# A change to a kernel

A Trainium2 kernel in Tile. Each change is traced through the code before it is run; then its result is given, and at the end why.

## The inputs

From the reference program:

~~~python
kernel_name = 'mk_xattn_ffn_d2_seqx_r4_2a03cb'
~~~

The reference program's inputs, by name, type and shape:

~~~text
x: float32 [4, 512, 512]
ctx_2048: float32 [4, 1024, 512]
mask_BxS2_bk0: bool [4, 1024]
L0_xattn_decay: float32 []
L0_xattn_W_in: float32 [512, 512]
L0_xattn_b_in: float32 [512]
L0_xattn_W_out: float32 [512, 512]
L0_xattn_b_out: float32 [512]
L0_xattn_gamma: float32 [512]
L0_xattn_beta: float32 [512]
L0_ffn_SU_ug: float32 [512]
L0_ffn_SU_dp: float32 [2048]
L0_ffn_Wscale_ug: float32 [4096]
L0_ffn_Wscale_dp: float32 [512]
L0_ffn_W_up: float32 [2048, 512]
L0_ffn_W_gate: float32 [2048, 512]
L0_ffn_W_down: float32 [512, 2048]
L1_ffn_gate_kernel: float32 [512, 32]
L1_ffn_gate_proj: float32 [32, 512, 192]
L1_ffn_up_proj: float32 [32, 512, 192]
L1_ffn_down_proj: float32 [32, 192, 512]
~~~

## The kernel

This version passes the check below. Parts that the changes do not touch are left out, as marked.

~~~python
import math
from contextlib import ExitStack
import concourse.bass as bass
import concourse.tile as tile
from concourse import mybir
from concourse.masks import make_identity, make_upper_triangular
from concourse._compat import with_exitstack
F32 = mybir.dt.float32
I32 = mybir.dt.int32
U8 = mybir.dt.uint8
AF = mybir.ActivationFunctionType
ALU = mybir.AluOpType
AX = mybir.AxisListType
PSUM = bass.MemoryType.PSUM
DRAM = bass.MemoryType.DRAM
P = 128
EPS = 1e-5
NEG = 1e30
TOP_K = 8
EARLY = 6
ER = 2
CUT = 11
FIXED = (
# ... lines 24 to 28 left out
SPARE = 1024
LW = 16
def most_extra(tokens: int, experts: int) -> int:
    pairs, least = tokens * TOP_K, min(t * q for t, q in FIXED)
    return max(
        min(m * -(-(tokens - least) // P), (pairs - m * least + m * (P - 1)) // P)
        for m in range(1, experts + 1)
    )
@with_exitstack
def kernel_body(
# ... lines 39 to 57 left out
    w_down_t: bass.AP,
    router: bass.AP,
    w_gu: bass.AP,
    w_dn: bass.AP,
    hadamard: bass.AP,
    out: bass.AP,
):
    nc = tc.nc
    B, S, D = x.shape
    M = cn.shape[1]
    FF = w_up_t.shape[1]
    E, MI, _ = w_dn.shape
    NT = B * S
    NTT = NT // P
    TPB = S // P
    DC = D // P
    MC = M // P
    FC = FF // P
    NX = most_extra(NT, E)
    LS = NT + 272
    BL = P * SPARE // LW
    IL = -(-(E * LS + P) // BL) * BL
    XW = D + E
    xf = x.rearrange("b s d -> (b s) d")
    of = out.rearrange("b s d -> (b s) d")
    const = ctx.enter_context(tc.tile_pool(name="const", bufs=1))
    small = ctx.enter_context(tc.tile_pool(name="small", bufs=8))
    big = ctx.enter_context(tc.tile_pool(name="big", bufs=1))
    layers = ctx.enter_context(ExitStack())
    lay = layers.enter_context(tc.tile_pool(name="lay", bufs=1))
    dram = ctx.enter_context(tc.tile_pool(name="dram", bufs=1, space=DRAM))
    xn_d = dram.tile([NT + SPARE, XW], F32, name="xn_d")
    xa_d = dram.tile([CUT * P + P, XW], F32, name="xa_d")
    il_d = dram.tile([IL, LW], I32, name="il_d")
    xe_d = dram.tile([1, NX], I32, name="xe_d")
    xi_d = dram.tile([P, NX], I32, name="xi_d")
    hot_d = dram.tile([NX, E], F32, name="hot_d")
    ident = const.tile([P, P], F32, name="ident")
    make_identity(nc, ident)
    ones = const.tile([P, P], F32, name="ones")
    nc.vector.memset(ones, 1.0)
    eps_t = const.tile([P, 1], F32, name="eps_t")
    nc.vector.memset(eps_t, EPS)
    x_sb = lay.tile([P, NTT, D], F32, name="x_sb")
    def blank_rows():
        room = x_sb[:, NTT - TPB :, :].rearrange("p t d -> p (t d)")
        zeros = room[:, :XW]
        nc.gpsimd.memset(zeros, 0.0)
        fill = room[:, SPARE : 2 * SPARE].bitcast(I32)
        some = SPARE // P
        nc.gpsimd.iota(
            fill.rearrange("p (n f w) -> p n f w", f=some, w=LW),
            pattern=[[0, SPARE // LW // some], [1, some], [0, LW]],
            base=NT,
            channel_multiplier=some,
        )
        for i in range(SPARE // P):
# ... lines 115 to 121 left out
    def load_x(b):
        return nc.sync.dma_start(
            out=x_sb[:, b * TPB : (b + 1) * TPB, :],
            in_=xf[b * S : (b + 1) * S, :].rearrange("(c p) d -> p c d", p=P),
        )
    def ln_stats(src):
        st = small.tile([P, 6], F32, tag="st", name="st")
        nc.vector.bn_stats(st, src)
        mv = small.tile([P, 2], F32, tag="mv", name="mv")
        nc.vector.bn_aggr(mv, st)
        sd = small.tile([P, 1], F32, tag="sd", name="sd")
        nc.scalar.activation(sd, mv[:, 1:2], AF.Sqrt, bias=eps_t)
        rstd = small.tile([P, 1], F32, tag="rstd", name="rstd")
        nc.vector.reciprocal(rstd, sd)
        nmr = small.tile([P, 1], F32, tag="nmr", name="nmr")
# ... lines 137 to 140 left out
    def normalize(dst, src):
        _, rstd, nmr = ln_stats(src)
        nc.scalar.activation(dst, src, AF.Identity, bias=nmr, scale=rstd)
    def transpose_to(ps_pool, src, dst):
        n = src.shape[1] // P
        ps = ps_pool.tile([P, 512], F32, tag="tr", name="tr")
        for c in range(n):
            nc.tensor.transpose(
                ps[:, c * P : (c + 1) * P], src[:, c * P : (c + 1) * P], ident
            )
        nc.scalar.copy(dst, ps[:, : n * P].rearrange("p (c t) -> p c t", t=P))
    with tc.tile_pool(name="ffw", bufs=1) as ffw, tc.tile_pool(
        name="fwork", bufs=2
    ) as fwork, tc.tile_pool(name="fh", bufs=4) as fh, tc.tile_pool(
        name="ps_dn", bufs=1, space=PSUM
    ) as ps_dn:
        zero = ctx.enter_context(ExitStack())
        f0 = zero.enter_context(tc.tile_pool(name="f0", bufs=1))
        ps_gu = zero.enter_context(tc.tile_pool(name="ps_gu", bufs=3, space=PSUM))
        ps_t0 = zero.enter_context(tc.tile_pool(name="ps_t0", bufs=1, space=PSUM))
        HS, HB = S // 2, TPB // 2
        def wide(i, n, w):
            return big.tile([P, n, w], F32, tag=f"big{i}", name=f"big{i}")
# ... lines 164 to 168 left out
        kp = ffw.tile([1, 1], F32, name="kp")
        nc.scalar.dma_start(out=kp, in_=decay)
        load_x(0)
        def load_cn(dst, b, c0, n):
            nc.sync.dma_start(
                out=dst,
                in_=cn[b, c0 * P : (c0 + n) * P, :].rearrange("(c p) d -> p c d", p=P),
            )
        def load_square(dst, w):
            nc.sync.dma_start(out=dst, in_=w.rearrange("(c p) e -> p c e", p=P))
# ... lines 179 to 184 left out
        b_in_t = f0.tile([B - 1, D], F32, name="b_in_t")
        nc.sync.dma_start(out=b_in_t, in_=b_in.partition_broadcast(B - 1))
        b_out_t = f0.tile([P, D], F32, name="b_out_t")
        nc.sync.dma_start(out=b_out_t, in_=b_out.partition_broadcast(P))
        gamma_t = ffw.tile([P, D], F32, name="gamma_t")
        nc.sync.dma_start(out=gamma_t, in_=gamma.partition_broadcast(P))
        su_t = ffw.tile([P, D], F32, name="su_t")
        nc.sync.dma_start(out=su_t, in_=su_ug.partition_broadcast(P))
        sud_t = ffw.tile([P, FC], F32, name="sud_t")
        nc.sync.dma_start(out=sud_t, in_=su_dp)
        wsu_t = ffw.tile([P, 2 * FC], F32, name="wsu_t")
        nc.sync.dma_start(out=wsu_t, in_=ws_ug)
        wgu = ffw.tile([P, 2, DC, FF], F32, name="wgu")
        wgt, wup = wgu[:, 0, :, :], wgu[:, 1, :, :]
        wdn = ffw.tile([P, FC, D], F32, name="wdn")
# ... lines 200 to 211 left out
        wsd_t = ffw.tile([P, D], F32, name="wsd_t")
        nc.sync.dma_start(out=wsd_t, in_=ws_dp.partition_broadcast(P))
        def rstd_of(sd):
            rstd = small.tile([P, 1], F32, tag="rstd", name="rstd")
            nc.vector.reciprocal(rstd, sd)
            return rstd
        def stats(src):
            st = small.tile([P, 6], F32, tag="st", name="st")
            nc.vector.bn_stats(st, src)
            mv = small.tile([P, 2], F32, tag="mv", name="mv")
            nc.vector.bn_aggr(mv, st)
            sd = small.tile([P, 1], F32, tag="sd", name="sd")
            nc.scalar.activation(sd, mv[:, 1:2], AF.Sqrt, bias=eps_t)
            return mv, sd
        def scaled(dst, src, mv, sd):
            rstd = rstd_of(sd)
            nmr = small.tile([P, 1], F32, tag="nmr", name="nmr")
            nc.vector.scalar_tensor_tensor(
                out=nmr, in0=mv[:, 0:1], scalar=-1.0, in1=rstd, op0=ALU.mult, op1=ALU.mult
            )
            nc.scalar.activation(dst, src, AF.Identity, bias=nmr, scale=rstd)
        xts, xhs, summ = {}, {}, {}
        def normal_rows(b, ts, ys, got=None):
            if got is None:
                got = {i: stats(x_sb[:, b * TPB + i, :]) for i in ts}
            for i in ts:
                xt = x_sb[:, b * TPB + i, :]
                scaled(ys[i], xt, *got[i])
                nc.gpsimd.tensor_add(xt, xt, beta_t)
        def rows_of(b, ts, ys, mul=None, ps_t=None):
            xs = {i: x_sb[:, b * TPB + i, :] for i in ts}
# ... lines 243 to 259 left out
            for i in ts:
                yield "DVE", 0.4, True, 1.0
                zs[i] = fwork.tile([P, D], F32, tag="z", name="z")
                scaled(zs[i], xs[i], *got[i])
            for i in ts:
                yield "DVE", 2.4, True, 0.3
                (mul or nc.gpsimd.tensor_mul)(zs[i], zs[i], su_t)
                s = fwork.tile([P, D], F32, tag="s", name="s", bufs=1)
                r = fwork.tile([P, D], F32, tag="r", name="r", bufs=1)
# ... lines 269 to 273 left out
        def half_transform(z, s, r):
            zv = z.rearrange("p (h l c) -> p h l c", h=2, l=2)
            sv = s.rearrange("p (h l c) -> p h l c", h=2, l=2)
            nc.vector.tensor_add(sv[:, :, 0, :], zv[:, :, 0, :], zv[:, :, 1, :])
            nc.vector.tensor_sub(sv[:, :, 1, :], zv[:, :, 0, :], zv[:, :, 1, :])
            H = D // 2
            nc.vector.tensor_add(r[:, :H], s[:, :H], s[:, H:])
            nc.vector.tensor_sub(r[:, H:], s[:, :H], s[:, H:])
        def prep_had(b, cols, ps_h=None):
            if b not in xhs:
                xhs[b] = wide(b % 2, DC, S)
            for c in range(DC):
                ps = (ps_h or ps_gu).tile([P, 512], F32, tag="gu", name="gu")
                n = cols.stop - cols.start
                nc.tensor.matmul(ps[:, :n], had, xts[b][:, c, cols], start=True, stop=True)
                nc.scalar.copy(xhs[b][:, c, cols], ps[:, :n])
        def gate_up(b, fc, cols, h, between=lambda: None):
            n = cols.stop - cols.start
            fs = bass.ts(fc, P)
            g = ps_gu.tile([P, 512], F32, tag="gu", name="gu")
            u = ps_gu.tile([P, 512], F32, tag="gu", name="gu")
# ... lines 295 to 302 left out
            sg = f0.tile([P, S], F32, tag="sg", name="sg", bufs=2)
# ... lines 304 to 310 left out
        def accumulators():
            return [
                ps_dn.tile([P, 512], F32, tag=f"dn{i}", name=f"dn{i}") for i in range(TPB)
            ]
        def down(acc, h, fc):
            for i, ps in enumerate(acc):
                nc.tensor.matmul(
                    ps[:, :D], h[:, i * P : (i + 1) * P], wdn[:, fc, :],
                    start=(fc == 0), stop=(fc == FC - 1),
                )
        def finish_rows(b, acc):
            for i, ps in enumerate(acc):
                xt = x_sb[:, b * TPB + i, :]
                y = fwork.tile([P, D], F32, tag="y", name="y")
                nc.vector.tensor_mul(y, ps[:, :D], wsd_t)
                nc.gpsimd.tensor_add(xt, xt, y)
        def prep_summary(b, ps_t=None):
            ps = (ps_t or ps_t0).tile([P, 512], F32, tag="tr", name="tr")
            nc.tensor.matmul(ps[:, :D], pick[:, b - 1, :], summary, start=True, stop=True)
            summ[b] = fwork.tile([P, D], F32, tag="summ", name="summ", bufs=1)
            nc.vector.tensor_copy(summ[b], ps[:, :D])
        class spread:
            def tile(*_, tag, name, n=iter(range(TPB))):
                return ps_dn.tile([P, 512], F32, tag=f"dn{next(n)}", name="tr")
        def to_columns(ps, row, n, rhs):
            w = rhs.shape[-1]
            for c in range(DC):
                nc.tensor.matmul(
                    ps[:, c * w : (c + 1) * w], row[:n, c * P : (c + 1) * P], rhs,
                    start=True, stop=True,
                )
        def product(ps, cols, wt):
            for c in range(DC):
                nc.tensor.matmul(
                    ps, cols[:, c, :], wt[:, c, :], start=(c == 0), stop=(c == DC - 1)
                )
        def with_b_in(dst, ps, n):
            nc.vector.scalar_tensor_tensor(
                out=dst, in0=b_in_t[:n, :], scalar=wbar[:n, :], in1=ps,
                op0=ALU.mult, op1=ALU.add,
            )
        HF = FC // 2
        tws = {}
        def block(b, k, t):
            return xhs[b][:, 2 * k : 2 * k + 2, t * HS : (t + 1) * HS]
        def block_sums(b):
            if b in tws:
                return
            tw = wide((b + 1) % 2, 4, S).rearrange("p i (k s) -> p i k s", s=HS)
            ts = [tw[:, i] for i in range(4)]
            nc.vector.tensor_sub(ts[0], block(b, 0, 1), block(b, 0, 0))
            nc.vector.tensor_sub(ts[2], block(b, 1, 1), block(b, 0, 1))
            nc.vector.tensor_sub(ts[1], block(b, 1, 1), ts[0])
            nc.vector.tensor_sub(ts[3], block(b, 1, 0), ts[1])
            tws[b] = ts
        sums = [None] * 4
        def weight(j, r, k):
            fs = bass.ts(r * HF + j, P)
            return wgu[:, :, 2 * k : 2 * k + 2, fs]
        def weight_sum(i, j):
            new = ffw.tile([P, 2, 2, P], F32, tag=f"s{i}", name=f"s{i}")
            op, a, c = (
                (nc.vector.tensor_add, weight(j, 1, 0), weight(j, 1, 1)),
                (nc.vector.tensor_sub, sums[0], weight(j, 0, 0)),
                (nc.vector.tensor_sub, weight(j, 0, 0), weight(j, 1, 0)),
                (nc.vector.tensor_sub, weight(j, 0, 1), sums[1]),
            )[i]
            op(new, a, c)
            sums[i] = new
        engines = {mybir.EngineType.PE, mybir.EngineType.DVE, mybir.EngineType.Activation}
        with tc.manual_schedule(engines=engines):
            nc.scalar.activation(kp, kp, AF.Sigmoid)
            beta_t = ffw.tile([P, D], F32, name="beta_t")
            nc.scalar.dma_start(out=beta_t, in_=beta.partition_broadcast(P))
            had = ffw.tile([P, P], F32, name="had")
# ... lines 386 to 389 left out
            while n < M:
# ... lines 391 to 396 left out
                if n < M:
                    k2 = small.tile([1, 1], F32, tag="k2", name="k2")
                    nc.vector.tensor_mul(k2, kp, kp)
                    kp = k2
            wps = ps_t0.tile([P, 512], F32, tag="tr", name="tr")
# ... lines 402 to 407 left out
            wcol = ffw.tile([P, MC], F32, name="wcol")
            nc.vector.tensor_copy(wcol, wps[:, :MC])
            wsum = small.tile([P, 1], F32, tag="wsum", name="wsum")
            nc.vector.reduce_sum(wsum, wcol, AX.X)
            got.update({i: stats(x_sb[:, i, :]) for i in range(2, TPB)})
            cps = ps_t0.tile([P, 512], F32, tag="tr", name="tr")
# ... lines 414 to 419 left out
            wbps = ps_gu.tile([P, 512], F32, tag="gu", name="gu")
            nc.tensor.matmul(wbps[:, 0:1], ones, wsum, start=True, stop=True)
            wbar = ffw.tile([P, 1], F32, name="wbar")
            nc.vector.tensor_copy(wbar, wbps[:, 0:1])
            row = fwork.tile([1, D], F32, tag="s", name="s", bufs=1)
            nc.vector.tensor_copy(row, cps[0:1, :D])
            cols = ps_t0.tile([P, 512], F32, tag="tr", name="tr")
            to_columns(cols, row, 1, ones[0:1, 0:1])
            csum = small.tile([P, DC, 1], F32, tag="csum", name="csum", bufs=1)
            nc.vector.tensor_copy(csum, cols[:, :DC].unsqueeze(2))
            sps = ps_gu.tile([P, 512], F32, tag="gu", name="gu")
            product(sps[0:1, :D], csum, win0)
            row = fwork.tile([1, D], F32, tag="r", name="r", bufs=1)
            with_b_in(row, sps[0:1, :D], 1)
            cols = ps_t0.tile([P, 512], F32, tag="tr", name="tr")
            to_columns(cols, row, 1, ones[0:1, :])
            stb = fwork.tile([P, DC, P], F32, tag="z", name="z")
            nc.vector.tensor_copy(stb, cols[:, : DC * P].rearrange("p (c m) -> p c m", m=P))
            sps = ps_gu.tile([P, 512], F32, tag="gu", name="gu")
            product(sps[:, :D], stb, room)
            summ[0] = fwork.tile([P, D], F32, tag="summ", name="summ", bufs=1)
            nc.vector.tensor_add(summ[0], sps[:, :D], b_out_t)
            def fold(cs):
                for c in cs:
                    ps = ps_gu.tile([P, 512], F32, tag="gu", name="gu")
                    nc.tensor.matmul(ps[:, :D], had, wdn[:, c, :], start=True, stop=True)
                    nc.scalar.copy(wdn[:, c, :], ps[:, :D])
# ... lines 447 to 457 left out
            pick = ffw.tile([B - 1, B - 1, P], F32, name="pick")
            one_of = f0.tile([P, B - 1, B - 1], F32, name="one_of")
# ... lines 460 to 465 left out
            def across():
                W = D // 4
# ... lines 468 to 479 left out
            summary = ffw.tile([B - 1, D], F32, name="summary")
            def other_summaries():
# ... lines 482 to 484 left out
                cps = ps_t0.tile([P, 512], F32, tag="tr", name="tr")
                for b in range(1, B):
                    acc = fwork.tile([P, D], F32, tag="y", name="y")
                    for c0 in range(0, MC, 2):
                        part = room[:, c0 % 4 : c0 % 4 + 2, :]
                        load_cn(part, b, c0, 2)
                        for c in range(2):
                            w = wcol[:, c0 + c : c0 + c + 1]
                            yield "DVE", 0.8, False, 0.3
                            if c0 + c == 0:
                                nc.vector.tensor_scalar_mul(acc, part[:, c, :], w)
                            else:
                                nc.vector.scalar_tensor_tensor(
                                    out=acc, in0=part[:, c, :], scalar=w, in1=acc,
# ... lines 499 to 505 left out
                row = fwork.tile([n, D], F32, tag="s", name="s", bufs=1)
                yield "DVE", 0.7, True, 0.3
                nc.vector.tensor_copy(row, cps[:n, :D])
                for wt in (load, room):
                    yield "PE", 1.0, True, 0.3
                    cols = ps_t0.tile([P, 512], F32, tag="tr", name="tr")
                    to_columns(cols, row, n, ident[:n, :n])
                    yield "DVE", 0.2, True, 0.3
                    csum = small.tile([P, DC, n], F32, tag="csum3", name="csum3", bufs=2)
# ... lines 515 to 518 left out
                    ps = ps_t0.tile([P, 512], F32, tag="tr", name="tr")
                    product(ps[:n, :D], csum, wt)
                    yield "DVE", 0.8, True, 0.3
                    if wt is load:
                        row = fwork.tile([n, D], F32, tag="r", name="r", bufs=1)
                        with_b_in(row, ps[:n, :D], n)
                    else:
                        nc.vector.tensor_add(summary, ps[:n, :D], b_out_t[:n, :])
                load_x(1)
                yield "PE", 0.9, True, 6.0
                prep_summary(1)
                y1 = [fwork.tile([P, D], F32, tag="y", name="y") for _ in range(2)] * 2
# ... lines 531 to 536 left out
            def other_half():
                yield from rows_of(0, range(HB, TPB), ys, nc.vector.tensor_mul)
                yield "PE", 1.8, True, 0.6
                prep_had(0, slice(HS, S))
                gen = other_summaries()
                works.append([gen, next(gen), 0.0])
            works = [[g, next(g), 0.0] for g in (other_half(), across())]
            pe = dve = 0.0
            UNIT = 4 * HS * 1.675e-3
            def run(units, to_evict):
# ... lines 547 to 550 left out
                while going:
                    going = False
                    for work in works:
                        gen, (engine, busy, needs, after), ready = work
                        if engine == "PE":
# ... lines 556 to 558 left out
                            work[2] = pe + after
                        else:
                            begins = max(dve, ready if needs else 0.0)
                            if begins > dve + 0.1 or begins + busy > pe + to_evict * UNIT + 1.2:
                                continue
# ... lines 564 to 569 left out
            def evicted():
                nonlocal dve
                dve = max(dve, pe + UNIT) + 0.5
# ... lines 573 to 577 left out
            def down_both(fc, after):
                down(acc[:HB], hid[:, fc, :], fc)
                run(1, 1 + after)
                down(acc[HB:], hs.pop(fc), fc)
                run(1, after)
            LATE = 4
            for fc in range(FC):
                if fc % 2 == 0:
                    h = fh.tile([P, S], F32, tag="h", name="h")
# ... lines 587 to 604 left out
        with tc.tile_pool(name="st", bufs=1) as st, tc.tile_pool(
            name="ps_q", bufs=1, space=PSUM
        ) as ps_q, tc.manual_schedule(engines=engines):
            class in_turn:
                n = 0
                def tile(*_, tag=None, name="q"):
                    i = in_turn.n % 4
                    in_turn.n += 1
                    return ps_q.tile([P, 512], F32, tag=f"q{i}", name=name)
            def products(b, j, among):
                ts = tws[b]
                def product(w, x):
                    q = in_turn.tile()
                    for m in range(2):
                        for k in range(2):
                            nc.tensor.matmul(
                                q[:, m * HS : (m + 1) * HS], w[:, m, k, :], x[:, k, :],
                                start=(k == 0), stop=(k == 1),
                            )
                    return q
                h = [fh.tile([P, S], F32, tag="h", name="h") for _ in range(2)]
                p1, u1, u2 = (
                    st.tile([P, 512], F32, tag=f"u{i}", name=f"u{i}") for i in range(3)
                )
                def gate(q, r):
                    fc = r * HF + j
                    sg = st.tile([P, HS], F32, tag="sg", name="sg", bufs=2)
                    nc.scalar.activation(
                        sg, q[:, :HS], AF.Silu, scale=wsu_t[:, FC + fc : FC + fc + 1]
                    )
                    return sg
                def up(q, r, t, sg):
                    fc = r * HF + j
                    nc.vector.scalar_tensor_tensor(
                        out=h[r][:, t * HS : (t + 1) * HS], in0=q[:, HS:],
                        scalar=wsu_t[:, fc : fc + 1], in1=sg, op0=ALU.mult, op1=ALU.mult,
                    )
# ... lines 642 to 671 left out
            def side(b):
                groups = [range(HB), range(HB, TPB)]
                got, gens = {}, {}
                def look(g):
                    got[g] = {i: stats(x_sb[:, b * TPB + i, :]) for i in groups[g]}
                def begin(g):
                    ys = [fwork.tile([P, D], F32, tag="y", name="y") for _ in range(2)] * 2
                    normal_rows(b, groups[g], ys, got[g])
                    gens[g] = rows_of(b, groups[g], ys, None, in_turn)
                    next(gens[g])
                def step(g, n=1):
                    for _ in range(n):
                        next(gens[g], None)
                def ready():
                    prep_had(b, slice(0, S), in_turn)
                    block_sums(b)
# ... lines 688 to 705 left out
            def down_of(work, among=lambda: None):
                b, j, h = work
                if j == 0:
                    accs[b] = accumulators()
                down(accs[b], h[0], j)
                among()
                down(accs[b], h[1], HF + j)
                if j == HF - 1:
                    finish_rows(b, accs.pop(b))
            for b in range(1, B):
# ... lines 716 to 722 left out
                for j in range(HF):
                    def at(place):
                        todo.get((j, place), lambda: None)()
                    h = products(b, j, lambda: at(0))
                    at(1)
                    if j == 0:
                        if work:
                            down_of(work)
                        at(2)
                    else:
                        down_of(work, lambda: at(2))
                    work = (b, j, h)
            down_of(work)
    route_p = ctx.enter_context(tc.tile_pool(name="route", bufs=1, side="right"))
    K = TOP_K
    upper = route_p.tile([P, P], F32, name="upper")
    make_upper_triangular(nc, upper, 1.0, diag=False)
    ie_i = route_p.tile([P, E], I32, name="ie_i")
    nc.gpsimd.iota(ie_i, pattern=[[1, E]], base=0, channel_multiplier=0)
    ie = route_p.tile([P, E], F32, name="ie")
    nc.vector.tensor_copy(ie, ie_i)
    first = route_p.tile([P, E], F32, name="first")
    nc.vector.tensor_scalar(
        out=first, in0=ie, scalar1=LS / P, scalar2=1.0 / P, op0=ALU.mult, op1=ALU.add
    )
    tok = route_p.tile([P, NTT], I32, name="tok")
    nc.gpsimd.iota(tok, pattern=[[P, NTT]], base=0, channel_multiplier=1)
    base1 = route_p.tile([P, E], F32, name="base1")
    nc.vector.tensor_scalar(
        out=base1, in0=ie, scalar1=float(LS), scalar2=1.0, op0=ALU.mult, op1=ALU.add
    )
    nc.vector.tensor_scalar_add(base1[:, :EARLY], base1[:, :EARLY], float(ER * P))
    early1 = route_p.tile([P, E], F32, name="early1")
    nc.vector.memset(early1, 0.0)
    nc.vector.tensor_copy(early1[:, :EARLY], base1[:, :EARLY])
    most = route_p.tile([P, E], F32, name="most")
    for r, (nt, q) in enumerate(FIXED):
        nc.gpsimd.memset(most[:, r : r + 1], float(nt * q))
    xr_all = route_p.tile([P, 4, XW], F32, name="xr")
    xrs = [xr_all[:, i, :] for i in range(4)]
    slots = route_p.tile([P, NTT * K], I32, name="slots")
    cnt = route_p.tile([P, E], F32, name="cnt")
    big3 = ctx.enter_context(tc.tile_pool(name="big3", bufs=1, side="right"))
    ew = ctx.enter_context(tc.tile_pool(name="ew", bufs=3, side="right"))
    def fetch(e):
        gu = ew.tile([P, DC, 2 * MI], F32, tag="gu", name="gu")
        d1 = ew.tile([P, D], F32, tag="d1", name="d1")
        d2 = ew.tile([P, D], F32, tag="d2", name="d2")
        one = bass.ds(e, 1)
        nc.sync.dma_start(out=gu, in_=w_gu[one].rearrange("e p c m -> p (e c) m"))
        nc.sync.dma_start(out=d1, in_=w_dn[one, 0:P, :].rearrange("e p d -> (e p) d"))
        nc.sync.dma_start(out=d2[M2:, :], in_=w_dn[one, P:, :].rearrange("e p d -> (e p) d"))
        return gu, d1, d2
    gathers = []
    def gather(xg, src, idx, rows):
        ins = nc.gpsimd.indirect_dma_start(
            out=xg,
            out_offset=None,
            in_=src[:, :],
            in_offset=bass.IndirectOffsetOnAxis(ap=idx, axis=0),
            bounds_check=rows - 1,
            oob_is_err=False,
        ).ins
        gathers.append(ins)
        return ins
    def read_lists(dst, src):
        ins = nc.sync.dma_start(out=dst, in_=src).ins
        for s in scatters:
            tc.add_manual_dep(
                ins, s.name,
                mybir.DependencyInfo(mybir.DependencyClass.Sync, mybir.DependencyReason.DATA),
                reason="lists written",
            )
    scatters, begun = [], []
    ps_t = ctx.enter_context(
        tc.tile_pool(name="ps_t", bufs=2, space=PSUM, reuse_waits="tile")
    )
    ps_o = ctx.enter_context(
        tc.tile_pool(name="ps_o", bufs=2, space=PSUM, reuse_waits="tile")
    )
    M2 = MI - P
    UP, LOW = slice(M2, P), slice(0, M2)
    early_p = ctx.enter_context(ExitStack())
    ee = early_p.enter_context(tc.tile_pool(name="ee", bufs=2, side="right"))
    with tc.tile_pool(name="ctx2", bufs=1) as ctx2, tc.tile_pool(
        name="aw", bufs=2
    ) as aw:
        aps_s = ctx.enter_context(ExitStack())
        ps_s = aps_s.enter_context(tc.tile_pool(name="ps_s", bufs=2, space=PSUM))
        router_t = aw.tile([P, DC, E], F32, tag="router", name="router_t", bufs=1)
        nc.sync.dma_start(out=router_t, in_=router.rearrange("(c p) e -> p c e", p=P))
        scale = 1.0 / math.sqrt(D)
        keys, values, biases, valids = {}, {}, {}, {}
        def load_ctx(b):
            def half_of(i, n, w):
                pool = ctx2 if b % 2 else big3 if i == 3 else big
                i = (2, 0, 1, 3)[i]
                return pool.tile([P, n, w], F32, tag=f"big{i}", name=f"big{i}")
            keys[b] = [half_of(i, DC, M // 2) for i in range(2)]
            values[b] = [half_of(2 + i, MC // 2, D) for i in range(2)]
            for h in range(2):
                half = bass.ts(h, M // 2)
                nc.sync.dma_start(
                    out=keys[b][h], in_=ct[b, :, half].rearrange("(c p) m -> p c m", p=P)
                )
            for h in range(2):
                half = bass.ts(h, M // 2)
                nc.sync.dma_start(
                    out=values[b][h], in_=cn[b, half, :].rearrange("(c p) d -> p c d", p=P)
                )
            mrow = aw.tile([P, M], U8, tag="mrow", name="mrow")
            nc.scalar.dma_start(out=mrow, in_=mask[b].partition_broadcast(P))
            biases[b] = aw.tile([P, M], F32, tag="mb", name="mb")
            nc.vector.tensor_scalar(
                out=biases[b], in0=mrow, scalar1=NEG, scalar2=-NEG, op0=ALU.mult, op1=ALU.add
            )
            valids[b] = aw.tile([P, 1], F32, tag="valid", name="valid")
            nc.vector.reduce_max(valids[b], mrow, AX.X)
        xns, probs, chosen = {}, {}, {}
        early, early_xg = [], {}
        run = first
        def norm_q(t):
            xns[t] = aw.tile([P, D], F32, tag="xq", name="xq")
            normalize(xns[t], x_sb[:, t, :])
        def scores(t):
            b = t // TPB
            qt = aw.tile([P, DC, P], F32, tag="qt", name="qt")
            transpose_to(ps_t, xns.pop(t), qt)
            ps = ps_s.tile([P, M], F32, tag="sc", name="sc")
            for h in range(2):
                for c in range(DC):
                    nc.tensor.matmul(
                        ps[:, bass.ts(h, M // 2)], qt[:, c, :], keys[b][h][:, c, :],
                        start=(c == 0), stop=(c == DC - 1),
                    )
            s = aw.tile([P, M], F32, tag="s", name="s", bufs=3)
            nc.vector.scalar_tensor_tensor(
                out=s, in0=ps, scalar=scale, in1=biases[b], op0=ALU.mult, op1=ALU.add
            )
            nmx = small.tile([P, 1], F32, tag="nmx", name="nmx")
            nc.vector.tensor_reduce(nmx, s, AX.X, ALU.max, negate=True)
            den = small.tile([P, 1], F32, tag="den", name="den")
            nc.scalar.activation(s, s, AF.Exp, bias=nmx, accum_out=den)
            rinv = small.tile([P, 1], F32, tag="rinv", name="rinv")
            nc.vector.reciprocal(rinv, den)
            nc.vector.tensor_mul(rinv, rinv, valids[b])
            probs[t] = (s, rinv)
        def readout(t, among=lambda: None):
            b = t // TPB
            s, rinv = probs.pop(t)
            pt = aw.tile([P, MC, P], F32, tag="pt", name="pt")
# ... lines 874 to 878 left out
            ps = ps_o.tile([P, 512], F32, tag="o", name="o")
# ... lines 880 to 893 left out
        def choose(t):
            xr = xrs[t % len(xrs)]
            rt = aw.tile([P, DC, P], F32, tag="rt", name="rt")
            transpose_to(ps_t, xr[:, :D], rt)
            yield
            ps = ps_o.tile([P, 512], F32, tag="o", name="o")
            for c in range(DC):
                nc.tensor.matmul(
                    ps[:, :E], rt[:, c, :], router_t[:, c, :], start=(c == 0), stop=(c == DC - 1)
                )
            lg = aw.tile([P, E], F32, tag="lg", name="lg")
            nc.vector.tensor_copy(lg, ps[:, :E])
            top = small.tile([P, K], F32, tag="top", name="top")
            nc.vector.max(top, lg)
            nmx = small.tile([P, 1], F32, tag="nmt", name="nmt")
            nc.vector.tensor_scalar_mul(nmx, top[:, 0:1], -1.0)
            ex = aw.tile([P, E], F32, tag="ex", name="ex")
            nc.scalar.activation(ex, lg, AF.Exp, bias=nmx)
            sel = aw.tile([P, E], F32, tag="sel", name="sel", bufs=3)
            nc.vector.match_replace(sel, top, lg, -3.0e38)
            nc.vector.tensor_single_scalar(sel, sel, -2.9e38, ALU.is_lt)
            den = small.tile([P, 1], F32, tag="dent", name="dent")
# ... lines 916 to 924 left out
        def place_rows(t):
            nonlocal run
            sel = chosen.pop(t)
            ps = ps_o.tile([P, 512], F32, tag="o", name="o")
            nc.tensor.matmul(ps[:, :E], upper, sel, start=True, stop=False)
            nc.tensor.matmul(ps[:, :E], ones, run, start=False, stop=True)
            nxt = aw.tile([P, E], F32, tag="run", name="run")
            nc.vector.tensor_add(nxt, run, sel)
            run = nxt
            val = aw.tile([P, E], F32, tag="val", name="val")
            nc.vector.tensor_mul(val, ps[:, :E], sel)
            slot1 = small.tile([P, K], F32, tag="slot1", name="slot1")
            nc.vector.max(slot1, val)
            nc.vector.tensor_scalar_add(slots[:, t * K : (t + 1) * K], slot1, -1.0)
            entry = aw.tile([P, LW], I32, tag="entry", name="entry")
            nc.vector.tensor_copy(entry, tok[:, t : t + 1].to_broadcast([P, LW]))
            for k in range(K):
                j = t * K + k
                ins = nc.gpsimd.indirect_dma_start(
                    out=il_d[:, :],
                    out_offset=bass.IndirectOffsetOnAxis(ap=slots[:, j : j + 1], axis=0),
                    in_=entry,
                    in_offset=None,
                    bounds_check=IL - 1,
                    oob_is_err=False,
                ).ins
                if scatters:
                    tc.declare_no_dep(ins, group="rows", reason="rows of different pairs")
                tc.add_to_no_dep_group("rows", ins)
                scatters.append(ins)
        def start_early():
            nonlocal run
            ps = ps_o.tile([P, 512], F32, tag="o", name="o")
            nc.tensor.matmul(ps[:, :E], ones, run, start=True, stop=True)
            nxt = aw.tile([P, E], F32, tag="run", name="run")
            nc.vector.tensor_tensor(nxt, ps[:, :E], early1, ALU.max)
            run = aw.tile([P, E], F32, tag="run", name="run")
            nc.vector.tensor_scalar_mul(run, nxt, 1.0 / P)
            entries = ee.tile([P, ER * P], F32, tag="h1", name="h1").bitcast(I32)
            entries = entries[:, : EARLY * ER * LW].rearrange("p (e v) -> p e v", e=EARLY)
            read_lists(
                entries,
# ... lines 967 to 970 left out
            ids = route_p.tile([P, EARLY, ER], I32, name="ids")
            nc.vector.tensor_copy(
                ids, entries.rearrange("p e (c w) -> p e c w", w=LW)[:, :, :, 0]
            )
            near = route_p.tile([P, EARLY, ER], I32, name="near")
            nc.vector.tensor_scalar_min(near, ids, float(CUT * P))
            early.extend((ids[:, e, :], near[:, e, :]) for e in range(EARLY))
        def early_rows(e):
            if e < 4:
                i = (2, 0, 1, 3)[e]
                pool = big3 if i == 3 else big
                xg = pool.tile([P, ER, XW], F32, tag=f"big{i}", name=f"big{i}")
            else:
                xg = ee.tile([P, ER, XW], F32, tag="xg", name="xg")
            for c in range(ER):
                gather(xg[:, c, :], xa_d, early[e][1][:, c : c + 1], CUT * P + P)
            early_xg[e] = xg
        load_ctx(0)
        def whole(gen):
            for _ in gen:
                pass
        for step in range(NTT):
            if step % TPB == 1 and step // TPB + 1 < B:
                load_ctx(step // TPB + 1)
            norm_q(step)
            if 1 <= step:
                scores(step - 1)
            if 2 <= step:
                whole(readout(step - 2))
            if 3 <= step:
                whole(choose(step - 3))
            if 4 <= step:
                place_rows(step - 4)
            if step - 4 == CUT - 1:
# ... lines 1005 to 1013 left out
        def dn_tile():
            dn_at.append(None)
            pool, tag = banks[len(dn_at) % len(banks)]
            return pool.tile([P, 512], F32, tag=tag, name="dn")
        def copy(i, dst, ps):
            if i % 2:
                nc.vector.tensor_copy(dst, ps)
            else:
                nc.scalar.copy(dst, ps)
        def silu_up(mul_in, h1, h2, sg, s2, nt, q):
            n = nt * q
            nc.scalar.activation(sg[:, :n], mul_in()[:, :n], AF.Silu)
            mul = nc.vector.tensor_mul(h1[:, :n], mul_in()[:, :n], sg[:, :n]).ins
            p = mul_in()
            nc.scalar.activation(s2[M2:, :n], p[:M2, :n], AF.Silu)
            for o in range(min(2, nt)):
                def odd(v):
                    return v.rearrange("p (t q) -> p t q", q=q)[:, o::2, :]
                half = LOW if o else UP
                nc.vector.tensor_mul(odd(h2[half, :n]), odd(p[M2:, :n]), odd(s2[M2:, :n]))
            return mul
        def down(h1, h2, nt, q, d1, d2):
            ps = [dn_tile() for _ in range(nt)]
            for i, p in enumerate(ps):
                nc.tensor.matmul(p[:q, :D], h1[:, bass.ts(i, q)], d1, start=True, stop=False)
            for i, p in enumerate(ps):
                half = LOW if i % 2 else UP
                nc.tensor.matmul(
                    p[:q, :D], h2[half, bass.ts(i, q)], d2[half, :], start=False, stop=True
                )
            return ps
        def finish(i, ps, y, weight):
            if i % 2:
                nc.vector.tensor_scalar_mul(y, ps, weight)
            else:
                nc.scalar.activation(y, ps, AF.Copy, scale=weight)
        xgts, hs = {}, {}
        def T(e):
            xgt = xgts[e] = ee.tile([P, DC, ER * P], F32, tag="xgt", name="xgt")
            for c in range(DC):
                ps = ps_t.tile([P, 512], F32, tag="tr", name="tr")
                for h in range(ER):
                    nc.tensor.transpose(
                        ps[:, h * P : (h + 1) * P],
                        early_xg[e][:, h, c * P : (c + 1) * P], ident,
                    )
                copy(c, xgt[:, c, :], ps[:, : ER * P])
                yield
        def G(e, fill=iter(()), between=lambda: None):
            xgt = xgts.pop(e)
            h1, h2 = (ee.tile([P, ER * P], F32, tag=f"h{i}", name=f"h{i}") for i in (1, 2))
            sg, s2 = (
                ee.tile([P, ER * P], F32, tag=f"sg{i}", name=f"sg{i}", bufs=1) for i in (1, 2)
            )
            order = iter(range(3))
            def product():
# ... lines 1070 to 1072 left out
                p = ps_g.tile([P, 512], F32, tag="g", name="g")
# ... lines 1074 to 1084 left out
        def D_(e):
            xg = early_xg[e]
            _, d1, d2 = wts.pop(e)
            for i, p in enumerate(down(*hs.pop(e), ER, P, d1, d2)):
                finish(i, p[:, :D], xg[:, i, :D], xg[:, i, D + e : D + e + 1])
            if e + 3 < EARLY:
                wts[e + 3] = fetch(e + 3)
        last = NTT - 1
        scores(last)
        aps_s.close()
        ps_g = ctx.enter_context(
            tc.tile_pool(name="ps_g", bufs=2, space=PSUM, reuse_waits="tile")
        )
        ps_d = ctx.enter_context(
            tc.tile_pool(name="ps_d", bufs=2, space=PSUM, reuse_waits="tile")
# ... lines 1100 to 1102 left out
        with tc.manual_schedule(engines=order):
            t0, t1 = T(0), T(1)
            def parts_of(*steps):
                steps = iter(steps)
                return lambda: next(steps, lambda: None)()
            def lists_and_rows(t, e):
                place_rows(t)
                with tc.issue_after(scatters[-1]):
                    early_rows(e)
# ... lines 1112 to 1129 left out
            ps = ps_o.tile([P, 512], F32, tag="o", name="o")
# ... lines 1131 to 1133 left out
    TM = max(t for t, _ in FIXED)
    banks = [(ps_d, "d")] * 2 + [(ps_o, "o")] * 2
    with tc.tile_pool(name="rw", bufs=1, reuse_waits="tile") as rw, tc.tile_pool(
        name="er", bufs=3, reuse_waits="tile"
    ) as er, tc.tile_pool(name="ei", bufs=2, reuse_waits="tile") as ei:
        square = [P, E, E]
        def outer(v):
            return v.unsqueeze(2).to_broadcast(square)
        def inner(v):
            return v.unsqueeze(1).to_broadcast(square)
        room = xr_all[:, :3, :].rearrange("p t d -> p (t d)")
        sq = room[:, : E * E].rearrange("p (a b) -> p a b", b=E)
# ... lines 1146 to 1153 left out
        hot = rw.tile(square, F32, name="hot")
        nc.vector.tensor_tensor(hot, inner(rank), outer(ie), ALU.is_equal)
        def by_rank(name, v, dtype=F32, scale=1.0, shift=0.0):
            nc.vector.tensor_mul(sq, hot, inner(v))
            f = next(rooms)
            nc.vector.reduce_sum(f, sq, AX.X)
            if dtype == F32:
                return f
            i = rw.tile([P, E], dtype, name=name)
            nc.vector.tensor_scalar_add(i, f, shift)
            return i
        order_i = by_rank("order", ie, I32)
        start_i = by_rank("start", base1, I32, shift=-1.0)
        def number(tile_, r, top):
            reg = nc.sync.alloc_register(f"r{tile_.name}{r}")
            tc.keep_in_program_order(
                nc.sync.load(reg, tile_[0:1, r : r + 1], bass_reorder=False)
            )
            return nc.sync.snap(reg, donate=True, min_val=0, max_val=top)
        def turn(xg, t0, nt, q):
            xgt = ei.tile([P, DC, 512], F32, tag="xgt", name="xgt")
            for c in range(DC):
                ps = ps_t.tile([P, 512], F32, tag="tr", name="tr")
                for h in range(nt):
                    nc.tensor.transpose(
                        ps[:, h * q : (h + 1) * q],
                        xg[:q, t0 + h, c * P : (c + 1) * P],
                        ident[:q, :q],
                    )
                copy(c, xgt[:, c, : nt * q], ps[:, : nt * q])
            return xgt
        def gate_up(gu, xgt, nt, q):
            n = nt * q
            h1, h2 = (ei.tile([P, 512], F32, tag=t, name=t) for t in ("h1", "h2"))
            sg, s2 = (ei.tile([P, 512], F32, tag=t, name=t, bufs=1) for t in ("sg", "s2"))
            order = iter(range(3))
            def product():
                k = next(order)
                p = ps_g.tile([P, 512], F32, tag="g", name="g")
                for c in range(DC):
                    nc.tensor.matmul(
                        p[:, :n], gu[:, c, k * P : (k + 1) * P], xgt[:, c, :n],
                        start=(c == 0), stop=(c == DC - 1),
                    )
                return p
# ... lines 1199 to 1201 left out
        def add_rows(y, idx):
            ins = nc.gpsimd.indirect_dma_start(
                out=of[:, :],
                out_offset=bass.IndirectOffsetOnAxis(ap=idx, axis=0),
# ... lines 1206 to 1215 left out
            for s in adds[-2]:
                tc.add_manual_dep(
# ... lines 1218 to 1224 left out
        def weights_of(xg, one, nt, q):
            w8 = er.tile([P, TM, E], F32, tag="w8", name="w8", bufs=1)
            w = er.tile([P, TM], F32, tag="w", name="w")
            nc.vector.tensor_mul(
                w8[:q, :nt, :], xg[:q, :nt, D:], one[:q].unsqueeze(1).to_broadcast([q, nt, E])
            )
            nc.vector.reduce_sum(w[:q, :nt], w8[:q, :nt, :], AX.X)
            return w
        class Fixed:
            def __init__(self, r, nt, q):
                self.r, self.nt, self.q = r, nt, q
            def load_list(self):
                nt, q = self.nt, self.q
                at = number(start_i, self.r, (E - 1) * LS)
                ids = er.tile([P, TM, LW], I32, tag="ids", name="ids", bufs=8)
                read_lists(
                    ids[:q, :nt, :].rearrange("p c w -> p (c w)"),
                    il_d[bass.ds(at, nt * q), :].rearrange("(p c) w -> p (c w)", c=nt),
                )
                self.ids = ids
            def load_rows(self):
                nt, q = self.nt, self.q
                self.xg = er.tile([P, TM, XW], F32, tag="xg", name="xg")
                for c in range(nt):
                    gather(self.xg[:q, c, :], xn_d, self.ids[:q, c, 0:1], NT + SPARE)
            def load_weights(self):
                self.wt = fetch(number(order_i, self.r, E - 1))
            def weights(self):
                return weights_of(self.xg, hot[:, self.r, :], self.nt, self.q)
        def output(x, t0, nt, h1, h2, w):
            q = x.q
            ps = down(h1, h2, nt, q, x.wt[1], x.wt[2])
            y = er.tile([P, 4, D], F32, tag="y", name="y")
            for i in range(nt):
                finish(i, ps[i][:q, :D], y[:q, i, :], w[:q, t0 + i : t0 + i + 1])
            with tc.issue_after(gathers[-1]):
                for i in range(nt):
                    add_rows(y[:q, i, :], x.ids[:q, t0 + i, 0:1])
# ... lines 1263 to 1277 left out
        def early_adds(e, after):
            with tc.issue_after(after):
                for i in range(ER):
                    add_rows(early_xg[e][:, i, :D], early[e][0][:, i : i + 1])
            adds.append([])
        LISTS = 5
# ... lines 1284 to 1309 left out
        def turned(k, t0, nt):
            xgt = turn(work[k].xg, t0, nt, work[k].q)
            if t0 + nt == work[k].nt and k + 3 < len(work):
                work[k + 3].load_rows()
            return xgt
# ... lines 1315 to 1336 left out
        n_f = rw.tile([P, E], F32, name="n_f")
        nc.vector.tensor_sub(n_f, by_rank("rows", cnt), most)
        n_i = rw.tile([P, E], I32, name="n_i")
# ... lines 1340 to 1344 left out
        nx_f = rw.tile([P, 1], F32, name="nx_f")
        nc.vector.reduce_sum(nx_f, n_f, AX.X)
        nx_i = rw.tile([1, 1], I32, name="nx_i")
        nc.vector.tensor_copy(nx_i, nx_f[0:1])
        nx = nc.values_load(nx_i[0:1, 0:1], min_val=0, max_val=NX)
        with tc.If(nx > 0):
            xe_i, xi = rw.tile([1, NX], I32, name="xe_i"), rw.tile([P, NX], I32, name="xi")
            with tc.tile_pool(name="rx", bufs=1) as rx:
                ends, step = n_f, 1
                while step < E:
                    nxt = rx.tile([P, E], F32, name=f"ends{step}")
# ... lines 1356 to 1358 left out
                ix_i = rx.tile([P, NX], I32, name="ix_i")
                nc.gpsimd.iota(ix_i, pattern=[[1, NX]], base=0, channel_multiplier=0)
                ix = rx.tile([P, NX], F32, name="ix")
                nc.vector.tensor_copy(ix, ix_i)
                pi = rx.tile([P, 1], I32, name="pi")
                nc.gpsimd.iota(pi, pattern=[[0, 1]], base=0, channel_multiplier=1)
                pf = rx.tile([P, 1], F32, name="pf")
                nc.vector.tensor_copy(pf, pi)
                order_f = rx.tile([P, E], F32, name="order_f")
                nc.vector.tensor_copy(order_f, order_i)
                first_r = rx.tile([P, E], F32, name="first_r")
                nc.vector.tensor_copy(first_r, start_i)
                nc.vector.tensor_add(first_r, first_r, most)
                ex = rx.tile([P, NX], F32, name="ex")
                at = rx.tile([P, NX], F32, name="at")
                row = rx.tile([P, NX], F32, name="row")
                for n0 in range(0, NX, 64):
                    ns = slice(n0, min(n0 + 64, NX))
                    shape = [P, ns.stop - n0, E]
                    def by_tile(v):
                        return v[:, ns].unsqueeze(2).to_broadcast(shape)
                    def by_expert(v):
                        return v.unsqueeze(1).to_broadcast(shape)
                    tab = big.tile(shape, F32, tag="big0", name="big0")
                    one = big.tile(shape, F32, tag="big1", name="big1")
# ... lines 1384 to 1404 left out
            with tc.For_i(0, nx, 1) as i:
                one = bass.ds(i, 1)
                e_t = er.tile([1, 1], I32, tag="e_t", name="e_t", bufs=1)
                nc.sync.dma_start(out=e_t, in_=xe_d[:, one])
                row = er.tile([P, 1], I32, tag="row", name="row", bufs=1)
                nc.sync.dma_start(out=row, in_=xi_d[:, one])
                hot_t = er.tile([P, E], F32, tag="hot", name="hot", bufs=1)
# ... lines 1412 to 1414 left out
                entry = er.tile([P, LW], I32, tag="ids1", name="ids1", bufs=1)
                gather(entry, il_d, row, IL)
                ids = entry.unsqueeze(1)
                e = nc.sync.value_load(e_t[0:1, 0:1], min_val=0, max_val=E - 1)
                x = Fixed(0, 1, P)
                x.wt, x.ids = fetch(e), ids
                x.xg = er.tile([P, TM, XW], F32, tag="xg", name="xg")
                gather(x.xg[:, 0, :], xn_d, entry[:, 0:1], NT + SPARE)
                hs = gate_up(x.wt[0], turn(x.xg, 0, 1, P), 1, P)
                output(x, 0, 1, *hs[:2], weights_of(x.xg, hot_t, 1, P))
                adds.append([])
_OUTS = [((4, 512, 512), "float32")]
def _laid_out(inputs):
    import numpy as np
    a = {k: np.asarray(v) for k, v in inputs.items()}
    def cols(v):
        return v.reshape(-1, P).T
# ... lines 1432 to 1438 left out
    laid = {
# ... lines 1440 to 1456 left out
        "w_down_t": a["L0_ffn_W_down"].T,
        "router": a["L1_ffn_gate_kernel"],
        "w_gu": gu,
        "w_dn": a["L1_ffn_down_proj"],
# ... lines 1461 to 1463 left out
def kernel(**inputs):
# ... lines 1465 to 1469 left out
    for name, a in _laid_out(inputs).items():
        arrays[f"in_{name}_dram"] = a
        args.append(
            nc.dram_tensor(
# ... lines 1474 to 1476 left out
    for i, (shape, dtype) in enumerate(_OUTS):
        dt = mybir.dt.from_np(_np.dtype(dtype))
        args.append(nc.dram_tensor(f"out_{i}_dram", shape, dt, kind="ExternalOutput").ap())
# ... lines 1480 to 1485 left out
~~~

## The check

Each version is built for the chip and then run in the instruction-level simulator with its race detector on. The run must end, and the outputs must be finite and agree with the reference within bounds. A version can fail by a data race, a semaphore race, a deadlock, NaN or inf, wrong values, a read of memory that it has not written, or a refusal by the build. The simulator fills memory that was never written with NaN and refuses most reads of bytes that still belong to an earlier tile. Tile gives a tile its slot at its first write; tiles of one tag take their slots in the order in which the code first writes them, while other ready work may be reordered; a deadlock over slots is found when the kernel is built.

## Change 1, to the kernel above

~~~diff
--- before.py
+++ after.py
@@ -745,8 +745,6 @@
     nc.vector.tensor_scalar(
         out=first, in0=ie, scalar1=LS / P, scalar2=1.0 / P, op0=ALU.mult, op1=ALU.add
     )
-    tok = route_p.tile([P, NTT], I32, name="tok")
-    nc.gpsimd.iota(tok, pattern=[[P, NTT]], base=0, channel_multiplier=1)
     base1 = route_p.tile([P, E], F32, name="base1")
     nc.vector.tensor_scalar(
         out=base1, in0=ie, scalar1=float(LS), scalar2=1.0, op0=ALU.mult, op1=ALU.add
@@ -810,7 +808,7 @@
         aps_s = ctx.enter_context(ExitStack())
         ps_s = aps_s.enter_context(tc.tile_pool(name="ps_s", bufs=2, space=PSUM))
         router_t = aw.tile([P, DC, E], F32, tag="router", name="router_t", bufs=1)
-        nc.sync.dma_start(out=router_t, in_=router.rearrange("(c p) e -> p c e", p=P))
+        first_q = big.tile([P, 4, D], F32, tag="big0", name="big0")
         scale = 1.0 / math.sqrt(D)
         keys, values, biases, valids = {}, {}, {}, {}
         def load_ctx(b):
@@ -842,7 +840,7 @@
         early, early_xg = [], {}
         run = first
         def norm_q(t):
-            xns[t] = aw.tile([P, D], F32, tag="xq", name="xq")
+            xns[t] = first_q[:, t, :] if t < 2 else aw.tile([P, D], F32, tag="xq", name="xq")
             normalize(xns[t], x_sb[:, t, :])
         def scores(t):
             b = t // TPB
@@ -937,7 +935,7 @@
             nc.vector.max(slot1, val)
             nc.vector.tensor_scalar_add(slots[:, t * K : (t + 1) * K], slot1, -1.0)
             entry = aw.tile([P, LW], I32, tag="entry", name="entry")
-            nc.vector.tensor_copy(entry, tok[:, t : t + 1].to_broadcast([P, LW]))
+            nc.gpsimd.iota(entry, pattern=[[0, LW]], base=t * P, channel_multiplier=1)
             for k in range(K):
                 j = t * K + k
                 ins = nc.gpsimd.indirect_dma_start(
@@ -986,6 +984,7 @@
                 gather(xg[:, c, :], xa_d, early[e][1][:, c : c + 1], CUT * P + P)
             early_xg[e] = xg
         load_ctx(0)
+        nc.sync.dma_start(out=router_t, in_=router.rearrange("(c p) e -> p c e", p=P))
         def whole(gen):
             for _ in gen:
                 pass
~~~

### Trace

1. The hunks, in diff order.
   - Setup: `tok` ([P, NTT] I32 in `route_p`) and its iota are removed.
   - Attention setup: the `router_t` load leaves its place, and `first_q = big.tile([P, 4, D], F32, tag="big0", ...)` is created in pool `big` (bufs=1).
   - `norm_q`: for t = 0 and 1 the destination becomes `first_q[:, t, :]`; otherwise it stays a fresh `xq` tile.
   - `place_rows`: `entry` ([P, LW] I32, tag `entry`, bufs 2) is filled by a gpsimd iota instead of a vector copy from `tok`.
   - After `load_ctx(0)`: the `router_t` load is placed here.

2. Removal of `tok`. The only printed reader is the replaced copy in `place_rows`. Does the new iota give the same numbers? The old value was P*t + p, from `pattern=[[P, NTT]]`, `channel_multiplier=1`, at column t. The new one has `base=t * P`, step 0 over 16 words, plus p. At t=0, p=5 both give 5; at t=7, p=5 both give 901; at t=15, p=127 both give 2047. Identical.

3. Legality and order of that iota. `entry` is an SBUF tile, and the kernel already writes I32 SBUF with gpsimd iota (`ie_i`). Its readers are the eight indirect DMAs with `in_=entry`, issued on gpsimd after it. Is program order relied on? No: the dependency on the tile is tracked and gets a semaphore. The tag has two slots, so the tile of t+2 gets one only after the release of an earlier tile of the tag. Closed.

4. `router_t` move. The tile is still made before the loop; its write is now the sync DMA after `load_ctx(0)`. The first printed reader is the matmul in `choose`, first called at step 3 with t=0, later in the code than the DMA. Read after write is tracked. Closed.

5. `first_q` and tag `big0`: who else uses that slot? `load_ctx(0)` calls `half_of(0..3)` with b=0. For i=0..2 the pool is `big`, for i=3 `big3`; then `i = (2, 0, 1, 3)[i]`. So `keys[0][0]` is big2, `keys[0][1]` is **big0**, `values[0][0]` is big1, and `values[0][1]` is big3 in `big3`. `first_q` and `keys[0][1]` therefore share a single slot. `big` has bufs=1, so only one can hold it.

6. Which one gets it first? The `tile()` call for `first_q` comes before `load_ctx(0)`, but a call takes no slot. The code's first write to `keys[0][1]` is `nc.sync.dma_start(out=keys[b][h], ...)` with h=1 inside `load_ctx(0)`. The first write to `first_q` is the activation in `normalize(xns[t], x_sb[:, t, :])`, at `norm_q(0)` in step 0, after `load_ctx(0)`. First writes of one tag keep code order, so `keys[0][1]` takes big0 once layer 0's tile is released, and `first_q` is behind it.

7. When is `keys[0][1]` released? After all its accessors: `scores(t)` with `b = t // TPB` = 0. From `_OUTS`, S=512, so TPB=4, and t = 0, 1, 2, 3 read `keys[b][h]` for h=1. Step 1 runs `scores(0)`, step 4 runs `scores(3)`.

8. What does `scores(0)` need? `transpose_to(ps_t, xns.pop(t), qt)` with `xns[0] = first_q[:, 0, :]`. That must be written by `norm_q(0)`, which waits for the slot. The slot is freed only after the h=1 matmuls of `scores(0)`, which read `qt`, which comes from `first_q`. The chain is: write of `first_q` → release of `keys[0][1]` → `scores(0)` matmul → `qt` → write of `first_q`. A closed ring.

9. Can reordering or the spare slots open the ring? The `xq` tag is not used for t=0 or 1, so no other storage serves. `ctx2` holds only odd batches. Reordering of ready work cannot put `first_q`'s write ahead, since first writes of a tag follow code order. Had `first_q` gone first, its release after `scores(1)` would itself have been blocked, because `scores(0)` also needs `keys[0][1]` in that slot. Both orders close the ring, so the finding does not hang on the order.

10. Space: `first_q` takes 4*512*4 = 8 KiB per partition on an existing tag, so no second slot is added. Nothing else follows from it.

11. Weighing. The iota and the router move close in steps 2 to 4. The slot cycle on big0 is certain on every schedule and needs no left-out line. Scheduling cannot place the write of `first_q`, so nothing reaches the simulator, and stale or wrong data is not reached. Forecast: a slot deadlock found while the kernel is built.

Verdict before the run: it deadlocks (chance of passing: 3 in 100).

### Result

The version deadlocked.

~~~text
DeadlockException: Deadlock detected!
Tile big2_4174 (needed by I-4178, InstDMACopy from kernel.py::823) is waiting for a slot of tag 'big2' (without tag= or offset=, a tile's tag is its name) of pool 'big' (bufs=1); all of that tag's slots are held by big2_3788.
Tile big0_3787 (needed by I-3813, InstActivation from kernel.py::143) is waiting for a slot of tag 'big0' (without tag= or offset=, a tile's tag is its name) of pool 'big' (bufs=1); all of that tag's slots are held by big0_3789.
Tile big1_4176 (needed by I-4180, InstDMACopy from kernel.py::828) is waiting for a slot of tag 'big1' (without tag= or offset=, a tile's tag is its name) of pool 'big' (bufs=1); all of that tag's slots are held by big1_3790.
Tile entry_4436 (needed by I-4437, InstIota from kernel.py::938) is waiting for a slot of tag 'entry' (without tag= or offset=, a tile's tag is its name) of pool 'aw' (bufs=2); all of that tag's slots are held by entry_4148, entry_4299.
Tile mb_4184 (needed by I-4185, InstTensorScalarPtr from kernel.py::834) is waiting for a slot of tag 'mb' (without tag= or offset=, a tile's tag is its name) of pool 'aw' (bufs=2); all of that tag's slots are held by mb_3798, mb_3824.
Tile valid_4186 (needed by I-4187, InstTensorReduce from kernel.py::838) is waiting for a slot of tag 'valid' (without tag= or offset=, a tile's tag is its name) of pool 'aw' (bufs=2); all of that tag's slots are held by valid_3800, valid_3826.
Tile big3_4177 (needed by I-4181, InstDMACopy from kernel.py::828) is waiting for a slot of tag 'big3' (without tag= or offset=, a tile's tag is its name) of pool 'big3' (bufs=1); all of that tag's slots are held by big3_3791.
Tile big2_4736 (needed by I-4740, InstDMACopy from kernel.py::823) is waiting for a slot of tag 'big2' (without tag= or offset=, a tile's tag is its name) of pool 'ctx2' (bufs=1); all of that tag's slots are held by big2_3814.
[cut]
~~~

## Trying a fix

Steps 5 to 8 found it: `big0_3787` is `first_q`, needed by the activation I-3813 of `norm_q(0)`, and holder `big0_3789` is `keys[0][1]`. The other printed waits follow; the message is cut. `first_q` needs storage outside batch 0's context; idle `xgt` of `ee` supplies it.

~~~diff
--- before.py
+++ after.py
@@ -809,5 +809,5 @@
         ps_s = aps_s.enter_context(tc.tile_pool(name="ps_s", bufs=2, space=PSUM))
         router_t = aw.tile([P, DC, E], F32, tag="router", name="router_t", bufs=1)
-        first_q = big.tile([P, 4, D], F32, tag="big0", name="big0")
+        first_q = ee.tile([P, 2, D], F32, tag="xgt", name="xgt")
         scale = 1.0 / math.sqrt(D)
         keys, values, biases, valids = {}, {}, {}, {}
~~~

`norm_q(0)` can now write at once: the printed users of `xgt` in `ee` are the later `T(e)` tiles, and `first_q` is released after the transposes of `scores(1)`. Two rows of 512 floats take 4 KiB per partition, as do `DC` = 4 rows of 256, so the pool does not grow. Only t = 0 and 1 index the tile. The remaining risk is a fault of the iota in `place_rows` that the deadlock hid, or a left-out use; both look small. Chance of passing: 91 in 100.

The patched version passed the check.

The pass confirms that the ring is gone and that the iota for `entry` and the moved `router_t` load hold under the check; neither was tested alone, and the patched version was not run on a chip. The patch cures the fault. It gives up the reuse of `big0` and the two spare rows of `first_q`.

## Why change 1 failed

The rule is Tile's slot order: a tile takes its slot at its first write, not at the `tile()` call, and first writes of one tag keep code order. A tile queued on a single slot must therefore not supply data that a reader of the slot's holder needs. Before the change the first queries were `xq` tiles of pool `aw`, on a tag that shares no slot with the keys, so `norm_q(0)` could run while the keys stayed in place.

On a chip. The build stops while the instructions are being ordered, so no program exists and nothing reaches a chip.

The trace in hindsight. Steps 5 to 8 decided it, and they hold. Step 9 is false in "its release after `scores(1)` would itself have been blocked" and "Both orders close the ring": the last reads of `first_q` are the transposes of `scores(1)`, which read no keys, and `ps_t` has 2 buffers and `qt` 2. With the other first-write order those transposes could run and free the slot (not run). The finding therefore does rest on step 6. The patched version keeps the iota for `entry` and the moved `router_t` load and passes, which agrees with steps 2 to 4 under the check. No deciding step rested on a left-out line.

To carry over. When a change places a new tile on an existing tag with one buffer, resolve which other tiles map to that tag (here through the permutation in `half_of`), order them by first write, and check that none of the holder's readers needs data from the waiting tile (here `scores(0)` does, though the last reader `scores(3)` does not read it). A tag with more buffers can close the same ring once all its slots are held by such tiles.
